# Wait pruning and reordering in a hand-synchronised cross-attention and group-norm kernel: affine split, rounding and softmax-inverse moves, fewer semaphore waits

A Trainium2 kernel in raw Bass, reviewed for correctness before it was run.

## The reference

~~~python
import numpy as np
import jax
import jax.numpy as jnp
def _softmax(x, axis=-1):
    return jax.nn.softmax(x, axis=axis)
def _gelu(x):
    return jax.nn.gelu(x, approximate=True)
def _silu(x):
    return jax.nn.silu(x)
def _sigmoid(x):
    return jax.nn.sigmoid(x)
def _layernorm(x, axis=-1, eps=1e-05):
    m = jnp.mean(x, axis=axis, keepdims=True)
    v = jnp.var(x, axis=axis, keepdims=True)
    return (x - m) / jnp.sqrt(v + eps)
def _scatter_add(tgt, idx, src, axis=0):
    return tgt.at[idx].add(src)
def _segment_sum(src, seg, n):
    return jax.ops.segment_sum(src, seg, n)
kernel_name = 'mk_xattn_seq_d1_seqx_r4_5ea32c'
def setup_inputs(seed: int=0):
    np.random.seed(seed)
    _w = jnp.asarray
    def _rec_inputs():
        import jax
        import jax.numpy as jnp
        _rk = jax.random.key(seed)
        x = -0.000125 + 0.9999 * jax.random.normal(jax.random.fold_in(_rk, 1), (32, 128, 1024), jnp.float32)
        _lenS = 128 - jax.random.randint(jax.random.fold_in(_rk, 7), (32,), 0, max(1, 128 // 4) + 1, jnp.int32)
        _lenS2 = 128 - jax.random.randint(jax.random.fold_in(_rk, 8), (32,), 0, max(1, 128 // 4) + 1, jnp.int32)
        _ctx_4096P = jax.random.normal(jax.random.fold_in(_rk, 11), (32, 16, 1024), jnp.float32)
        _ctx_4096c = jax.random.dirichlet(jax.random.fold_in(_rk, 511), 0.3 * jnp.ones((16,), jnp.float32), (32, 128))
        _ctx_4096t = jnp.einsum('bsk,bkd->bsd', _ctx_4096c, _ctx_4096P)
        _ctx_4096t = _ctx_4096t * jax.lax.rsqrt(jnp.mean(jnp.square(_ctx_4096t)) + 1e-12) * 0.953939
        ctx_4096 = -1.52775e-05 + 0.999936 * (_ctx_4096t + 0.3 * jax.random.normal(jax.random.fold_in(_rk, 611), (32, 128, 1024), jnp.float32))
        return (x, ctx_4096)
    x, ctx_4096 = _rec_inputs()
    def _L0_xattn_setup():
        import jax, jax.numpy as jnp
        import numpy as np
        NUM_HEADS = 8
        EPS = 1e-05
        def _conv1x1(W, b, t):
            return jnp.einsum('oc,bcl->bol', W, t) + b[None, :, None]
        key = jax.random.key(seed)
        ks = jax.random.split(key, 12)
        B, C, E, L = (16, 128, 128, 1024)
        s = lambda k, shape, sc=1.0: jax.random.normal(k, shape, dtype=jnp.float32) * sc
        return {'x': s(ks[0], (B, E, L)), 'y': s(ks[1], (B, C, L)), 'Wq': s(ks[2], (E, C), 0.02), 'bq': jnp.zeros((E,), jnp.float32), 'Wk': s(ks[3], (E, C), 0.02), 'bk': jnp.zeros((E,), jnp.float32), 'Wv': s(ks[4], (E, E), 0.02), 'bv': jnp.zeros((E,), jnp.float32), 'Wo': s(ks[5], (E, E), 0.02), 'bo': jnp.zeros((E,), jnp.float32), 'gn_w': jnp.ones((E,), jnp.float32), 'gn_b': jnp.zeros((E,), jnp.float32)}
    _L0_xattn_all = _L0_xattn_setup()
    _L0_xattn_in = {k: v for k, v in _L0_xattn_all.items() if k in ('Wq', 'bq', 'Wk', 'bk', 'Wv', 'bv', 'Wo', 'bo', 'gn_w', 'gn_b')}
    del _L0_xattn_all
    return {'x': x, 'ctx_4096': ctx_4096, 'L0_xattn_Wq': _L0_xattn_in['Wq'], 'L0_xattn_bq': _L0_xattn_in['bq'], 'L0_xattn_Wk': _L0_xattn_in['Wk'], 'L0_xattn_bk': _L0_xattn_in['bk'], 'L0_xattn_Wv': _L0_xattn_in['Wv'], 'L0_xattn_bv': _L0_xattn_in['bv'], 'L0_xattn_Wo': _L0_xattn_in['Wo'], 'L0_xattn_bo': _L0_xattn_in['bo'], 'L0_xattn_gn_w': _L0_xattn_in['gn_w'], 'L0_xattn_gn_b': _L0_xattn_in['gn_b']}
def reference(x, ctx_4096, L0_xattn_Wq, L0_xattn_bq, L0_xattn_Wk, L0_xattn_bk, L0_xattn_Wv, L0_xattn_bv, L0_xattn_Wo, L0_xattn_bo, L0_xattn_gn_w, L0_xattn_gn_b):
    import jax
    import jax.numpy as jnp
    def _L0_xattn_ref(x, y, Wq, bq, Wk, bk, Wv, bv, Wo, bo, gn_w, gn_b):
        import jax, jax.numpy as jnp
        import numpy as np
        NUM_HEADS = 8
        EPS = 1e-05
        def _conv1x1(W, b, t):
            return jnp.einsum('oc,bcl->bol', W, t) + b[None, :, None]
        B, E, Lx = x.shape
        H = NUM_HEADS
        Dh = E // H
        q = _conv1x1(Wq, bq, y).reshape(B, H, Dh, -1)
        k = _conv1x1(Wk, bk, y).reshape(B, H, Dh, -1)
        v = _conv1x1(Wv, bv, x).reshape(B, H, Dh, Lx)
        scores = jnp.einsum('bhdl,bhel->bhde', q, k) / jnp.sqrt(jnp.float32(E))
        attn = jax.nn.softmax(scores, axis=-1)
        out = jnp.einsum('bhde,bhel->bhdl', attn, v).reshape(B, E, Lx)
        o = _conv1x1(Wo, bo, out) + x
        mu = jnp.mean(o, axis=(1, 2), keepdims=True)
        var = jnp.var(o, axis=(1, 2), keepdims=True)
        o_hat = (o - mu) * jax.lax.rsqrt(var + EPS)
        return o_hat * gn_w[None, :, None] + gn_b[None, :, None]
    x = _L0_xattn_ref(x, ctx_4096, L0_xattn_Wq, L0_xattn_bq, L0_xattn_Wk, L0_xattn_bk, L0_xattn_Wv, L0_xattn_bv, L0_xattn_Wo, L0_xattn_bo, L0_xattn_gn_w, L0_xattn_gn_b)
    return x
_drawn_inputs = setup_inputs
def setup_inputs(seed=0):
    import zlib
    import numpy as np
    out = dict(_drawn_inputs(seed))
    spreads = {'L0_xattn_bq': (0.0, 0.575),
     'L0_xattn_bk': (0.0, 0.575),
     'L0_xattn_bv': (0.0, 0.678),
     'L0_xattn_bo': (0.0, 0.1),
     'L0_xattn_gn_w': (1.0, 0.2),
     'L0_xattn_gn_b': (0.0, 0.1)}
    factors = {'ctx_4096': 4.089, 'L0_xattn_Wq': 2.903, 'L0_xattn_Wk': 2.724}
    for name, (base, spread) in spreads.items():
        noise = np.random.default_rng([zlib.crc32(name.encode()), seed]).standard_normal(out[name].shape)
        drawn = base * np.exp(spread * noise) if base else spread * noise
        out[name] = jnp.asarray(drawn.astype(out[name].dtype))
    for name, factor in factors.items():
        out[name] = (out[name] * factor).astype(out[name].dtype)
    return out
~~~

## The kernel before

This version passed the check below.

~~~python
from contextlib import ExitStack
import concourse.bass as bass
from concourse import mybir
ALU = mybir.AluOpType
ACT = mybir.ActivationFunctionType
F32 = mybir.dt.float32
F32R = mybir.dt.float32r
HEADS = 8
EPS = 1e-5
OFF_HEAD = 1e30
SLOTS = 4
LAGS = 5
EARLY = 2
WARM_UP = 8
FILL = 1
def xattn_groupnorm_kernel(nc, x, yT, weights, biases, columns, out):
    B, E, L = x.shape
    C = yT.shape[2]
    P = 128
    assert E == P and C == P and L % (4 * P) == 0 and B % SLOTS == 0
    DH = E // HEADS
    CH = L // P
    HALF = L // 2
    HCH = CH // 2
    HL = 2 * C + 2
    SCALE = float(E) ** -0.5
    with ExitStack() as ctx:
        def sb(name, shape, dt=F32):
            return ctx.enter_context(nc.sbuf_tensor(name, shape, dt))
        def ps(name, shape, dt=F32):
            return ctx.enter_context(nc.psum_tensor(name, shape, dt))
        def sem(name):
            return ctx.enter_context(nc.semaphore(name))
        y_sb = sb("y_sb", [P, SLOTS, CH, C])
        x_sb = sb("x_sb", [P, SLOTS, L])
        out_sb = sb("out_sb", [P, SLOTS, L])
        hl_sb = sb("hl_sb", [P, SLOTS, CH, HL], F32R)
        lsuma = sb("lsuma", [P, CH // 4, C])
        lsumb = sb("lsumb", [P, CH // 4, C])
        lsum2 = sb("lsum2", [P, CH // 4, C])
        lsum = sb("lsum", [P, 2, C], F32R)
        b2_sb = sb("b2_sb", [P, 2, C], F32R)
        g_sb = sb("g_sb", [P, 2, C])
        s_sb = sb("s_sb", [P, 2])
        high_sb = sb("high_sb", [P, EARLY])
        p_sb = sb("p_sb", [P, 2, E])
        sbk_sb = sb("sbk_sb", [P, 2, E])
        sc_sb = sb("sc_sb", [P, 2, E])
        a_sb = sb("a_sb", [P, 2, E])
        r_sb = sb("r_sb", [P, 2, E])
        m_sb = sb("m_sb", [P, 2, E + 1])
        smin = sb("smin", [P, 2])
        zsum = sb("zsum", [P, 2])
        zinv = sb("zinv", [P, 2])
        bn = sb("bn", [P, 2, 2, 6])
        mv = sb("mv", [P, 2, 2])
        colsum = sb("colsum", [P, 2])
        st_in = sb("st_in", [P, 2, 3])
        cp = sb("cp", [P, 2])
        nvar = sb("nvar", [P, 2])
        veps = sb("veps", [P, 2])
        rstd = sb("rstd", [P, 2])
        wshift = sb("wshift", [P, 2])
        gain = sb("gain", [P, 3])
        shift = sb("shift", [P, 3])
        w_in = sb("w_in", [P, 4, P])
        wkT, woT, wv = w_in[:, 1, :], w_in[:, 2, :], w_in[:, 3, :]
        wqT = sb("wqT", [P, P])
        ident = sb("ident", [P, P + 1])
        ident_r = sb("ident_r", [P, P], F32R)
        onesn = sb("onesn", [P, P])
        ones_r = sb("ones_r", [P, 2], F32R)
        mask = sb("mask", [P, HEADS, DH])
        diag = sb("diag", [P, 2, E])
        bqB = sb("bqB", [P, E])
        bkB = sb("bkB", [P, E])
        bq_col = sb("bq_col", [P, 1])
        k0 = sb("k0", [P, E])
        cols = sb("cols", [P, 6])
        bq_raw, bk_raw, bv, bo, gn_w, gn_b = cols[:, 0:1], cols[:, 1:2], cols[:, 2:3], cols[:, 3:4], cols[:, 4:5], cols[:, 5:6]
        nhalf = sb("nhalf", [P, 1])
        warm = sb("warm", [P, 1])
        g_ps = ps("g_ps", [P, 512])
        ps_ps = ps("ps_ps", [P, 4, P])
        rm_ps = ps("rm_ps", [P, 512])
        st_ps = ps("st_ps", [P, 512])
        o_ps = ps("o_ps", [P, 2, L])
        row_ps = rm_ps[:, 0:2 * E].rearrange("p (v e) -> p v e", v=2)
        p_ps, sc_ps, r_ps, m_ps = ps_ps[:, 0, :], ps_ps[:, 1, :], rm_ps[:, 0:P], rm_ps[:, 256:256 + E + 1]
        s_ps = g_ps[:, 2 * C:2 * C + 1]
        early_ps = st_ps[:, 4:4 + 2 * EARLY]
        o_last = [g_ps[:, :], ps_ps[:, :, :].rearrange("p a b -> p (a b)")]
        y_in = [sem(f"y_in{k}") for k in range(SLOTS)]
        x_in = [sem(f"x_in{k}") for k in range(SLOTS)]
        out_done = [sem(f"out_done{k}") for k in range(SLOTS)]
        w_loaded = sem("w_loaded")
        c_loaded = sem("c_loaded")
        const_pool = sem("const_pool")
        const_dve = sem("const_dve")
        rows_ready = sem("rows_ready")
        bq_copied = sem("bq_copied")
        bk_copied = sem("bk_copied")
        wq_scaled = sem("wq_scaled")
        k0_ready = sem("k0_ready")
        h_ready = sem("h_ready")
        l_ready = sem("l_ready")
        lsuma_ready = sem("lsuma_ready")
        lsumb_ready = sem("lsumb_ready")
        lsum2_ready = sem("lsum2_ready")
        lsum_ready = sem("lsum_ready")
        hl_ready = sem("hl_ready")
        b2_copied = sem("b2_copied")
        g_ready = sem("g_ready")
        g_copied = sem("g_copied")
        s_copied = sem("s_copied")
        high_copied = sem("high_copied")
        low_ready = sem("low_ready")
        p_ready = sem("p_ready")
        p_copied = sem("p_copied")
        sbk_ready = sem("sbk_ready")
        sc_ready = sem("sc_ready")
        smin_ready = sem("smin_ready")
        exp_done = sem("exp_done")
        zinv_ready = sem("zinv_ready")
        a_ready = sem("a_ready")
        r_ready = sem("r_ready")
        r_copied = sem("r_copied")
        m_ready = sem("m_ready")
        m_copied = sem("m_copied")
        o_ready = sem("o_ready")
        bn_done = sem("bn_done")
        mv_ready = sem("mv_ready")
        pivot_ready = sem("pivot_ready")
        dev_ready = sem("dev_ready")
        q_ready = sem("q_ready")
        st_ready = sem("st_ready")
        nvar_ready = sem("nvar_ready")
        veps_ready = sem("veps_ready")
        rstd_ready = sem("rstd_ready")
        wshift_ready = sem("wshift_ready")
        affine_ready = sem("affine_ready")
        affine_dve = sem("affine_dve")
        normed = sem("normed")
        normed_dve = sem("normed_dve")
        LAST = B - 1
        def live(b):
            return 0 <= b < B
        def loads(b):
            return 16 * (b // SLOTS + 1)
        def batch(dram, b):
            return dram[bass.ds(b, 1)].rearrange("a p l -> p (a l)")
        def half_of(half):
            return slice(half * HALF, (half + 1) * HALF)
        def o_half(b, half):
            return o_last[half] if b == LAST else o_ps[:, b % 2, half_of(half)]
        block = ctx.enter_context(nc.Block())
        @block.sync
        def _(sp):
            def load_y(b):
                if not live(b):
                    return
                if b >= SLOTS:
                    sp.wait_ge(l_ready, 2 * (b - SLOTS + 1))
                sp.dma_start(y_sb[:, b % SLOTS, :, :].rearrange("p j c -> p (j c)"),
                             yT[bass.ds(b, 1)].rearrange("a (p j) c -> p (a j c)", p=P)).then_inc(y_in[b % SLOTS], 16)
            def load_x(b):
                if not live(b):
                    return
                if b >= SLOTS:
                    sp.wait_ge(o_ready, 2 * (b - SLOTS + 1))
                sp.dma_start(x_sb[:, b % SLOTS, :], batch(x, b)).then_inc(x_in[b % SLOTS], 16)
            def store(b):
                if not live(b):
                    return
                if b == LAST:
                    sp.wait_ge(normed_dve, 1)
                    sp.dma_start(batch(out, b)[:, half_of(1)], out_sb[:, b % SLOTS, half_of(1)]).then_inc(out_done[b % SLOTS], 16)
                    return
                sp.wait_ge(normed, b + 1)
                sp.dma_start(batch(out, b), out_sb[:, b % SLOTS, :]).then_inc(out_done[b % SLOTS], 16)
            for b in range(SLOTS):
                load_y(b)
            for t in range(B + LAGS):
                if t >= 1:
                    load_y(t + SLOTS - 1)
                load_x(t)
                store(t - 5)
            for k in range(SLOTS):
                sp.wait_ge(out_done[k], 16 * (B // SLOTS + (k == LAST % SLOTS)))
        @block.gpsimd
        def _(pool):
            nc.gpsimd.memset(nhalf[:, :], -0.5).then_inc(const_pool, 1)
            nc.gpsimd.memset(ident[:, 0:P], 0.0).then_inc(const_pool, 1)
            nc.gpsimd.memset(mask[:, :, :], 0.0).then_inc(const_pool, 1)
            pool.wait_ge(const_pool, 3)
            nc.gpsimd.affine_select(out=ident[:, 0:P], in_=ident[:, 0:P], compare_op=ALU.not_equal, fill=1.0,
                                    base=0, pattern=[[-1, P]], channel_multiplier=1).then_inc(const_pool, 1)
            nc.gpsimd.affine_select(out=mask[:, :, :], in_=mask[:, :, :], compare_op=ALU.is_ge, fill=OFF_HEAD,
                                    base=0, pattern=[[-DH, HEADS], [0, DH]], channel_multiplier=1).then_inc(const_pool, 1)
            pool.wait_ge(const_pool, 5)
            nc.gpsimd.affine_select(out=mask[:, :, :], in_=mask[:, :, :], compare_op=ALU.is_ge, fill=OFF_HEAD,
                                    base=DH - 1, pattern=[[DH, HEADS], [0, DH]], channel_multiplier=-1).then_inc(const_pool, 1)
            def low(b, half):
                return hl_sb[:, b % SLOTS, half * HCH:(half + 1) * HCH, C:2 * C].bitcast(F32)
            def fold_first(b):
                if not EARLY <= b < B:
                    return
                n = b - EARLY
                pool.wait_ge(l_ready, 2 * b + 1)
                if n >= 1:
                    pool.wait_ge(lsum2_ready, n)
                part = low(b, 0)
                nc.gpsimd.tensor_tensor(lsuma[:, :, :], part[:, 0:HCH // 2, :], part[:, HCH // 2:HCH, :],
                                        ALU.add).then_inc(lsuma_ready, 1)
            def fold_second(b):
                if not EARLY <= b < B:
                    return
                n = b - EARLY
                pool.wait_ge(l_ready, 2 * b + 2)
                if n >= 1:
                    pool.wait_ge(lsum2_ready, n)
                part = low(b, 1)
                nc.gpsimd.tensor_tensor(lsumb[:, :, :], part[:, 0:HCH // 2, :], part[:, HCH // 2:HCH, :],
                                        ALU.add).then_inc(lsumb_ready, 1)
            def fold_sum(b):
                if not EARLY <= b < B:
                    return
                n = b - EARLY
                pool.wait_ge(lsuma_ready, n + 1)
                pool.wait_ge(lsumb_ready, n + 1)
                if n >= 1:
                    pool.wait_ge(lsum_ready, n)
                nc.gpsimd.tensor_tensor(lsum2[:, :, :], lsuma[:, :, :], lsumb[:, :, :], ALU.add).then_inc(lsum2_ready, 1)
            def fold_last(b):
                if not EARLY <= b < B:
                    return
                n = b - EARLY
                pool.wait_ge(lsum2_ready, n + 1)
                if n >= 2:
                    pool.wait_ge(g_ready, b - 1)
                nc.gpsimd.tensor_tensor(lsum[:, b % 2, :], lsum2[:, 0, :], lsum2[:, 1, :], ALU.add).then_inc(lsum_ready, 1)
            def inverse_deviation(b):
                if not live(b):
                    return
                pool.wait_ge(veps_ready, b + 1)
                if b >= 2:
                    pool.wait_ge(affine_ready, b - 1)
                nc.gpsimd.tensor_tensor(rstd[:, b % 2:b % 2 + 1], veps[:, b % 2:b % 2 + 1], nhalf[:, :], ALU.pow).then_inc(rstd_ready, 1)
            fold_second(2)
            fold_first(2)
            fold_sum(2)
            fold_last(2)
            fold_first(3)
            for t in range(4, B + LAGS):
                inverse_deviation(t - 5)
                fold_second(t - 1)
                fold_sum(t - 1)
                fold_last(t - 1)
                fold_first(t)
        @block.scalar
        def _(act):
            act.wait_ge(const_pool, 1)
            nc.scalar.activation(warm[:, :], nhalf[:, :], ACT.Exp)
            act.dma_start(cols[:, :], columns).then_inc(c_loaded, 16)
            act.dma_start(w_in[:, :, :].rearrange("p w c -> p (w c)"), weights).then_inc(w_loaded, 16)
            def round_half(b, half):
                if not live(b):
                    return
                if half == 0:
                    act.wait_ge(y_in[b % SLOTS], loads(b))
                    if b >= SLOTS:
                        act.wait_ge(g_ready, b - SLOTS + 1)
                chunks = slice(half * HCH, (half + 1) * HCH)
                nc.scalar.copy(hl_sb[:, b % SLOTS, chunks, 0:C], y_sb[:, b % SLOTS, chunks, :]).then_inc(h_ready, 1)
            def bias_rows():
                act.wait_ge(rows_ready, 1)
                nc.scalar.copy(bqB[:, :], row_ps[:, 0, :]).then_inc(bq_copied, 1)
                nc.scalar.copy(bkB[:, :], row_ps[:, 1, :]).then_inc(bk_copied, 1)
            def copy_cross(b):
                if not live(b):
                    return
                act.wait_ge(hl_ready, b + 1)
                if b >= 2:
                    act.wait_ge(g_copied, b - 1)
                nc.scalar.copy(b2_sb[:, b % 2, :], g_ps[:, C:2 * C]).then_inc(b2_copied, 1)
            def scale_bk(b):
                if not live(b):
                    return
                if b == 0:
                    act.wait_ge(bk_copied, 1)
                act.wait_ge(s_copied, b + 1)
                if b >= 2:
                    act.wait_ge(sc_ready, b - 1)
                nc.scalar.mul(sbk_sb[:, b % 2, :], bkB[:, :], s_sb[:, b % 2:b % 2 + 1]).then_inc(sbk_ready, 1)
            def exponential(b):
                if not live(b):
                    return
                act.wait_ge(smin_ready, b + 1)
                if b >= 2:
                    act.wait_ge(r_ready, b - 1)
                nc.scalar.activation(a_sb[:, b % 2, :], sc_sb[:, b % 2, :], ACT.Exp, bias=smin[:, b % 2:b % 2 + 1], scale=-1.0,
                                     accum_out=zsum[:, b % 2:b % 2 + 1]).then_inc(exp_done, 1)
            def normalise(b):
                if not live(b):
                    return
                act.wait_ge(zinv_ready, b + 1)
                nc.scalar.mul(a_sb[:, b % 2, :], a_sb[:, b % 2, :], zinv[:, b % 2:b % 2 + 1]).then_inc(a_ready, 1)
            def copy_r(b):
                if not live(b):
                    return
                act.wait_ge(r_ready, b + 1)
                if b >= 2:
                    act.wait_ge(m_ready, b - 1)
                nc.scalar.copy(r_sb[:, b % 2, :], r_ps).then_inc(r_copied, 1)
            def gain_and_shift(b):
                if not 0 <= b < LAST:
                    return
                if b == 0:
                    act.wait_ge(c_loaded, 16)
                act.wait_ge(rstd_ready, b + 1)
                nc.scalar.mul(gain[:, b % 2:b % 2 + 1], gn_w, rstd[:, b % 2:b % 2 + 1])
                act.wait_ge(wshift_ready, b + 1)
                nc.scalar.activation(shift[:, b % 2:b % 2 + 1], wshift[:, b % 2:b % 2 + 1], ACT.Identity,
                                     bias=gn_b, scale=rstd[:, b % 2:b % 2 + 1]).then_inc(affine_ready, 1)
            def output(b):
                if not live(b):
                    return
                if b >= SLOTS:
                    act.wait_ge(out_done[b % SLOTS], loads(b - SLOTS))
                if b == LAST:
                    act.wait_ge(affine_dve, 1)
                    nc.scalar.activation(out_sb[:, b % SLOTS, half_of(0)], o_half(b, 0), ACT.Identity,
                                         bias=shift[:, 2:3], scale=gain[:, 2:3]).then_inc(normed, 1)
                    act.wait_ge(normed, B)
                    act.dma_start(batch(out, b)[:, half_of(0)], out_sb[:, b % SLOTS, half_of(0)]).then_inc(out_done[b % SLOTS], 16)
                    return
                act.wait_ge(affine_ready, b + 1)
                nc.scalar.activation(out_sb[:, b % SLOTS, :], o_ps[:, b % 2, :], ACT.Identity,
                                     bias=shift[:, b % 2:b % 2 + 1], scale=gain[:, b % 2:b % 2 + 1]).then_inc(normed, 1)
            round_half(0, 0)
            round_half(0, 1)
            bias_rows()
            round_half(1, 0)
            copy_cross(0)
            round_half(1, 1)
            round_half(2, 0)
            round_half(2, 1)
            scale_bk(0)
            round_half(3, 0)
            copy_cross(1)
            round_half(3, 1)
            exponential(0)
            normalise(0)
            scale_bk(1)
            copy_r(0)
            copy_cross(2)
            for t in range(4, B):
                exponential(t - 3)
                normalise(t - 3)
                gain_and_shift(t - 5)
                scale_bk(t - 2)
                copy_r(t - 3)
                round_half(t, 0)
                output(t - 5)
                copy_cross(t - 1)
                round_half(t, 1)
            b = LAST
            exponential(b - 2)
            normalise(b - 2)
            scale_bk(b - 1)
            gain_and_shift(b - 4)
            copy_r(b - 2)
            output(b - 4)
            exponential(b - 1)
            copy_cross(b)
            normalise(b - 1)
            scale_bk(b)
            copy_r(b - 1)
            gain_and_shift(b - 3)
            output(b - 3)
            exponential(b)
            normalise(b)
            copy_r(b)
            gain_and_shift(b - 2)
            output(b - 2)
            gain_and_shift(b - 1)
            output(b - 1)
            output(b)
        @block.vector
        def _(dve):
            nc.vector.memset(onesn[:, :], -1.0 / E).then_inc(const_dve, 1)
            nc.vector.memset(ones_r[:, :].bitcast(F32), 1.0).then_inc(const_dve, 1)
            nc.vector.memset(hl_sb[:, :, :, 2 * C:HL].bitcast(F32), 1.0).then_inc(const_dve, 1)
            dve.wait_ge(const_pool, 6)
            nc.vector.tensor_copy(ident_r[:, :], ident[:, 0:P]).then_inc(const_dve, 1)
            dve.wait_ge(c_loaded, 16)
            nc.vector.tensor_scalar(diag[:, 0, :], ident[:, 0:P], bq_raw, SCALE * E, ALU.mult, ALU.mult).then_inc(const_dve, 1)
            nc.vector.tensor_scalar(diag[:, 1, :], ident[:, 0:P], bk_raw, -float(E), ALU.mult, ALU.mult).then_inc(const_dve, 1)
            nc.vector.tensor_scalar(bq_col[:, :], bq_raw, -SCALE * L, None, ALU.mult).then_inc(const_dve, 1)
            def rest_half(b, half):
                if not live(b):
                    return
                chunks = slice(half * HCH, (half + 1) * HCH)
                dve.wait_ge(h_ready, 2 * b + 1 + half)
                nc.vector.tensor_tensor(hl_sb[:, b % SLOTS, chunks, C:2 * C], y_sb[:, b % SLOTS, chunks, :],
                                        hl_sb[:, b % SLOTS, chunks, 0:C].bitcast(F32), ALU.subtract).then_inc(l_ready, 1)
            def scale_wq():
                dve.wait_ge(w_loaded, 16)
                nc.vector.tensor_scalar(wqT[:, :], w_in[:, 0, :], -SCALE, None, ALU.mult).then_inc(wq_scaled, 1)
            def mask_and_bias():
                dve.wait_ge(bk_copied, 1)
                dve.wait_ge(const_dve, 7)
                nc.vector.scalar_tensor_tensor(out=k0[:, :], in0=bkB[:, :], scalar=bq_col[:, :],
                                               in1=mask[:, :, :].rearrange("p h d -> p (h d)"),
                                               op0=ALU.mult, op1=ALU.add).then_inc(k0_ready, 1)
            def add_gram(b):
                if not live(b):
                    return
                dve.wait_ge(g_ready, b + 1)
                if b >= 2:
                    dve.wait_ge(p_ready, b - 1)
                nc.vector.tensor_tensor(g_sb[:, b % 2, :], g_ps[:, 0:C], b2_sb[:, b % 2, :].bitcast(F32), ALU.add).then_inc(g_copied, 1)
            def copy_sum(b):
                if not live(b):
                    return
                dve.wait_ge(g_ready, b + 1)
                if b >= 2:
                    dve.wait_ge(sbk_ready, b - 1)
                if b < EARLY:
                    dve.wait_ge(high_copied, b + 1)
                    dve.wait_ge(low_ready, b + 1)
                    nc.vector.tensor_tensor(s_sb[:, b % 2:b % 2 + 1], early_ps[:, 2 * b:2 * b + 1], high_sb[:, b:b + 1],
                                            ALU.add).then_inc(s_copied, 1)
                else:
                    nc.vector.tensor_copy(s_sb[:, b % 2:b % 2 + 1], s_ps).then_inc(s_copied, 1)
            def copy_high_sum(b):
                dve.wait_ge(g_ready, b + 1)
                nc.vector.tensor_copy(high_sb[:, b:b + 1], s_ps).then_inc(high_copied, 1)
            def add_query_bias(b):
                if not live(b):
                    return
                if b == 0:
                    dve.wait_ge(bq_copied, 1)
                dve.wait_ge(s_copied, b + 1)
                dve.wait_ge(p_ready, b + 1)
                if b >= 2:
                    dve.wait_ge(sc_ready, b - 1)
                nc.vector.scalar_tensor_tensor(out=p_sb[:, b % 2, :], in0=bqB[:, :], scalar=s_sb[:, b % 2:b % 2 + 1],
                                               in1=p_ps, op0=ALU.mult, op1=ALU.add).then_inc(p_copied, 1)
            def minimum(b):
                if not live(b):
                    return
                if b == 0:
                    dve.wait_ge(k0_ready, 1)
                if b >= 2:
                    dve.wait_ge(exp_done, b - 1)
                dve.wait_ge(sc_ready, b + 1)
                nc.vector.tensor_tensor_reduce(out=sc_sb[:, b % 2, :], in0=sc_ps, in1=k0[:, :], scale=1.0,
                                               scalar=3e38, op0=ALU.add, op1=ALU.min,
                                               accum_out=smin[:, b % 2:b % 2 + 1]).then_inc(smin_ready, 1)
            def invert_sum(b):
                if not live(b):
                    return
                dve.wait_ge(exp_done, b + 1)
                nc.vector.reciprocal(zinv[:, b % 2:b % 2 + 1], zsum[:, b % 2:b % 2 + 1]).then_inc(zinv_ready, 1)
            def fold_matrix(b):
                if not live(b):
                    return
                dve.wait_ge(m_ready, b + 1)
                nc.vector.tensor_tensor_reduce(out=m_sb[:, b % 2, 0:E], in0=m_ps[:, 0:E], in1=ident[:, 0:P], scale=1.0,
                                               scalar=0.0, op0=ALU.add, op1=ALU.add, accum_out=colsum[:, b % 2:b % 2 + 1])
                nc.vector.tensor_tensor(m_sb[:, b % 2, E:E + 1], m_ps[:, E:E + 1], bo, ALU.add).then_inc(m_copied, 1)
            def pivot_column(b):
                if not live(b):
                    return
                dve.wait_ge(x_in[b % SLOTS], loads(b))
                dve.wait_ge(m_copied, b + 1)
                nc.vector.scalar_tensor_tensor(out=st_in[:, (b + 1) % 2, 2:3], in0=colsum[:, b % 2:b % 2 + 1],
                                               scalar=x_sb[:, b % SLOTS, 0:1], in1=m_sb[:, b % 2, E:E + 1],
                                               op0=ALU.mult, op1=ALU.add).then_inc(pivot_ready, 1)
            def statistics_of(b, half):
                if not live(b):
                    return
                dve.wait_ge(o_ready, 2 * b + 1 + half)
                nc.vector.bn_stats(bn[:, b % 2, half, :], o_half(b, half)).then_inc(bn_done, 1)
            def aggregate(b):
                if not live(b):
                    return
                dve.wait_ge(bn_done, 2 * b + 2)
                nc.vector.bn_aggr(mv[:, b % 2, :], bn[:, b % 2, :, :].rearrange("p a b -> p (a b)")).then_inc(mv_ready, 1)
            def deviation(b):
                if not live(b):
                    return
                dve.wait_ge(mv_ready, b + 1)
                nc.vector.tensor_tensor(st_in[:, b % 2, 0:1], mv[:, b % 2, 0:1], cp[:, b % 2:b % 2 + 1], ALU.add).then_inc(dev_ready, 1)
            def square(b):
                if not live(b):
                    return
                dve.wait_ge(dev_ready, b + 1)
                nc.vector.tensor_scalar(st_in[:, b % 2, 1:2], st_in[:, b % 2, 0:1], st_in[:, b % 2, 0:1], mv[:, b % 2, 1:2],
                                        ALU.mult, ALU.add).then_inc(q_ready, 1)
            def negative_variance(b):
                if not live(b):
                    return
                dve.wait_ge(st_ready, b + 2)
                nc.vector.tensor_scalar(nvar[:, b % 2:b % 2 + 1], st_ps[:, 0:1], st_ps[:, 0:1], st_ps[:, 1:2],
                                        ALU.mult, ALU.add).then_inc(nvar_ready, 1)
            def shift_by_pivot(b):
                if not live(b):
                    return
                dve.wait_ge(st_ready, b + 1)
                nc.vector.tensor_tensor(cp[:, b % 2:b % 2 + 1], m_sb[:, b % 2, E:E + 1], st_ps[:, 2:3], ALU.add)
            def weighted_shift(b):
                if not live(b):
                    return
                if b >= 2:
                    dve.wait_ge(affine_ready, b - 1)
                dve.wait_ge(st_ready, b + 2)
                nc.vector.scalar_tensor_tensor(out=wshift[:, b % 2:b % 2 + 1], in0=st_ps[:, 0:1], scalar=cp[:, b % 2:b % 2 + 1],
                                               in1=gn_w, op0=ALU.add, op1=ALU.mult).then_inc(wshift_ready, 1)
            def variance(b):
                if not live(b):
                    return
                if b >= LAST - 3:
                    dve.wait_ge(rstd_ready, b - 1)
                dve.wait_ge(nvar_ready, b + 1)
                nc.vector.tensor_scalar(veps[:, b % 2:b % 2 + 1], nvar[:, b % 2:b % 2 + 1], -1.0, EPS,
                                        ALU.mult, ALU.add).then_inc(veps_ready, 1)
            def last_output():
                h = LAST % 2
                dve.wait_ge(rstd_ready, B)
                nc.vector.tensor_tensor(gain[:, 2:3], gn_w, rstd[:, h:h + 1], ALU.mult)
                dve.wait_ge(wshift_ready, B)
                nc.vector.scalar_tensor_tensor(out=shift[:, 2:3], in0=wshift[:, h:h + 1], scalar=rstd[:, h:h + 1],
                                               in1=gn_b, op0=ALU.mult, op1=ALU.add).then_inc(affine_dve, 1)
                dve.wait_ge(out_done[LAST % SLOTS], loads(LAST - SLOTS))
                dve.wait_ge(affine_dve, 1)
                nc.vector.tensor_scalar(out_sb[:, LAST % SLOTS, half_of(1)], o_half(LAST, 1), gain[:, 2:3],
                                        shift[:, 2:3], ALU.mult, ALU.add).then_inc(normed_dve, 1)
            rest_half(0, 0)
            rest_half(0, 1)
            scale_wq()
            mask_and_bias()
            rest_half(1, 0)
            add_gram(0)
            copy_high_sum(0)
            rest_half(1, 1)
            copy_sum(0)
            add_query_bias(0)
            rest_half(2, 0)
            rest_half(2, 1)
            minimum(0)
            add_gram(1)
            copy_high_sum(1)
            invert_sum(0)
            copy_sum(1)
            add_query_bias(1)
            rest_half(3, 0)
            rest_half(3, 1)
            fold_matrix(0)
            pivot_column(0)
            minimum(1)
            shift_by_pivot(0)
            add_gram(2)
            invert_sum(1)
            for t in range(4, B):
                copy_sum(t - 2)
                if t > 4:
                    rest_half(t - 1, 1)
                statistics_of(t - 4, 0)
                statistics_of(t - 4, 1)
                add_query_bias(t - 2)
                aggregate(t - 4)
                deviation(t - 4)
                fold_matrix(t - 3)
                square(t - 4)
                pivot_column(t - 3)
                rest_half(t, 0)
                minimum(t - 2)
                negative_variance(t - 4)
                shift_by_pivot(t - 3)
                weighted_shift(t - 4)
                variance(t - 4)
                add_gram(t - 1)
                invert_sum(t - 2)
            b = LAST
            copy_sum(b - 1)
            statistics_of(b - 3, 0)
            rest_half(b, 1)
            add_query_bias(b - 1)
            statistics_of(b - 3, 1)
            aggregate(b - 3)
            fold_matrix(b - 2)
            minimum(b - 1)
            deviation(b - 3)
            pivot_column(b - 2)
            square(b - 3)
            invert_sum(b - 1)
            negative_variance(b - 3)
            variance(b - 3)
            copy_sum(b)
            weighted_shift(b - 3)
            add_gram(b)
            statistics_of(b - 2, 0)
            add_query_bias(b)
            fold_matrix(b - 1)
            statistics_of(b - 2, 1)
            minimum(b)
            shift_by_pivot(b - 2)
            pivot_column(b - 1)
            invert_sum(b)
            aggregate(b - 2)
            statistics_of(b - 1, 0)
            deviation(b - 2)
            square(b - 2)
            statistics_of(b - 1, 1)
            negative_variance(b - 2)
            variance(b - 2)
            fold_matrix(b)
            shift_by_pivot(b - 1)
            aggregate(b - 1)
            pivot_column(b)
            deviation(b - 1)
            weighted_shift(b - 2)
            square(b - 1)
            statistics_of(b, 0)
            negative_variance(b - 1)
            shift_by_pivot(b)
            weighted_shift(b - 1)
            variance(b - 1)
            statistics_of(b, 1)
            aggregate(b)
            deviation(b)
            square(b)
            negative_variance(b)
            variance(b)
            weighted_shift(b)
            last_output()
        @block.tensor
        def _(pe):
            def product(dst, lhsT, rhs, start=True, stop=True, **more):
                return nc.tensor.matmul(dst, lhsT, rhs, start=start, stop=stop, **more)
            def keep_busy(count):
                for _ in range(count):
                    product(o_ps[:, 1, 0:P], onesn[:, :], onesn[:, :])
            def gram(b, half):
                if not live(b):
                    return
                pe.wait_ge(l_ready, 2 * b + 1 + half)
                if half == 0 and b >= 1:
                    pe.wait_ge(g_copied, b)
                    if b <= EARLY:
                        pe.wait_ge(high_copied, b)
                    else:
                        pe.wait_ge(s_copied, b)
                for c in range(half * HCH, (half + 1) * HCH):
                    mm = product(g_ps[:, 0:HL], hl_sb[:, b % SLOTS, c, 0:C], hl_sb[:, b % SLOTS, c, :],
                                 start=(c == 0), stop=(c == CH - 1))
                if half == 1:
                    mm.then_inc(hl_ready, 1)
            def transpose_cross(b):
                if not live(b):
                    return
                pe.wait_ge(b2_copied, b + 1)
                transposed = product(g_ps[:, 0:C], b2_sb[:, b % 2, :], ident_r[:, :], start=False, skip_group_check=True)
                if b < EARLY:
                    transposed.then_inc(g_ready, 1)
                else:
                    pe.wait_ge(lsum_ready, b - EARLY + 1)
                    product(g_ps[:, 2 * C:HL], lsum[:, b % 2, :], ones_r[:, :], start=False,
                            skip_group_check=True).then_inc(g_ready, 1)
            def low_sum(b, chunks):
                if b >= 1:
                    pe.wait_ge(s_copied, b)
                for c in chunks:
                    low = product(early_ps[:, 2 * b:2 * b + 2], hl_sb[:, b, c, C:2 * C], ones_r[:, :],
                                  start=(c == 0), stop=(c == CH - 1))
                if CH - 1 in chunks:
                    low.then_inc(low_ready, 1)
            def query(b):
                if not live(b):
                    return
                if b == 0:
                    pe.wait_ge(wq_scaled, 1)
                pe.wait_ge(g_copied, b + 1)
                if b >= 1:
                    pe.wait_ge(smin_ready, b)
                product(p_ps, g_sb[:, b % 2, :], wqT[:, :]).then_inc(p_ready, 1)
            def scores(b):
                if not live(b):
                    return
                pe.wait_ge(p_copied, b + 1)
                pe.wait_ge(sbk_ready, b + 1)
                product(sc_ps, p_sb[:, b % 2, :], wkT, stop=False)
                product(sc_ps, wqT[:, :], sbk_sb[:, b % 2, :], start=False).then_inc(sc_ready, 1)
            def softmax_product(b):
                if not live(b):
                    return
                pe.wait_ge(a_ready, b + 1)
                if b >= 1:
                    pe.wait_ge(m_copied, b)
                product(r_ps, a_sb[:, b % 2, :], woT).then_inc(r_ready, 1)
            def value_product(b):
                if not live(b):
                    return
                pe.wait_ge(r_copied, b + 1)
                product(m_ps[:, 0:E], wv, r_sb[:, b % 2, :])
                product(m_ps[:, E:E + 1], r_sb[:, b % 2, :], bv).then_inc(m_ready, 1)
            def input_product(b, half):
                if not live(b):
                    return
                if half == 0:
                    pe.wait_ge(m_copied, b + 1)
                    pe.wait_ge(x_in[b % SLOTS], loads(b))
                    if 2 <= b < LAST:
                        pe.wait_ge(normed, b - 1)
                product(o_half(b, half), m_sb[:, b % 2, 0:E], x_sb[:, b % SLOTS, half_of(half)]).then_inc(o_ready, 1)
            def statistics(b):
                if live(b):
                    pe.wait_ge(q_ready, b + 1)
                if live(b + 1):
                    pe.wait_ge(pivot_ready, b + 2)
                if live(b) or live(b + 1):
                    part = slice(0 if live(b) else 2, 3 if live(b + 1) else 2)
                    product(st_ps[:, part], onesn[:, :], st_in[:, b % 2, part]).then_inc(st_ready, 1)
            pe.wait_ge(const_dve, 1)
            keep_busy(WARM_UP)
            pe.wait_ge(const_dve, 6)
            product(row_ps[:, :, :].rearrange("p v e -> p (v e)"), onesn[:, :],
                    diag[:, :, :].rearrange("p v e -> p (v e)")).then_inc(rows_ready, 1)
            gram(0, 0)
            gram(0, 1)
            low_sum(0, range(0, HCH))
            transpose_cross(0)
            low_sum(0, range(HCH, CH))
            keep_busy(FILL)
            query(0)
            gram(1, 0)
            gram(1, 1)
            scores(0)
            transpose_cross(1)
            low_sum(1, range(0, CH))
            query(1)
            gram(2, 0)
            softmax_product(0)
            gram(2, 1)
            value_product(0)
            scores(1)
            transpose_cross(2)
            statistics(-1)
            for t in range(4, B):
                input_product(t - 4, 0)
                input_product(t - 4, 1)
                softmax_product(t - 3)
                query(t - 2)
                gram(t - 1, 0)
                value_product(t - 3)
                gram(t - 1, 1)
                scores(t - 2)
                statistics(t - 4)
                transpose_cross(t - 1)
            b = LAST
            input_product(b - 3, 0)
            query(b - 1)
            input_product(b - 3, 1)
            softmax_product(b - 2)
            gram(b, 0)
            value_product(b - 2)
            scores(b - 1)
            gram(b, 1)
            input_product(b - 2, 0)
            statistics(b - 3)
            transpose_cross(b)
            softmax_product(b - 1)
            input_product(b - 2, 1)
            query(b)
            value_product(b - 1)
            scores(b)
            input_product(b - 1, 0)
            input_product(b - 1, 1)
            softmax_product(b)
            statistics(b - 2)
            value_product(b)
            input_product(b, 0)
            statistics(b - 1)
            input_product(b, 1)
            statistics(b)
_INS = ['x', 'ctx', 'weights', 'biases', 'columns']
_OUTS = [((32, 128, 1024), 'float32')]
def kernel(x, ctx_4096, L0_xattn_Wq, L0_xattn_bq, L0_xattn_Wk, L0_xattn_bk, L0_xattn_Wv, L0_xattn_bv,
           L0_xattn_Wo, L0_xattn_bo, L0_xattn_gn_w, L0_xattn_gn_b):
    import numpy as _np
    import concourse.bacc as _bacc
    from concourse import mybir as _mybir
    from concourse.bass_utils import run_bass_kernel_spmd as _run
    Wq, Wk, Wv, Wo = (_np.asarray(w) for w in (L0_xattn_Wq, L0_xattn_Wk, L0_xattn_Wv, L0_xattn_Wo))
    laid_out = {
        "x": _np.asarray(x),
        "ctx": _np.swapaxes(_np.asarray(ctx_4096), 1, 2),
        "weights": _np.concatenate([Wq.T, Wk.T, Wo.T, Wv], axis=1),
        "biases": _np.stack([_np.asarray(v) for v in (L0_xattn_bq, L0_xattn_bk)]),
        "columns": _np.stack([_np.asarray(v) for v in (L0_xattn_bq, L0_xattn_bk, L0_xattn_bv, L0_xattn_bo,
                                                       L0_xattn_gn_w, L0_xattn_gn_b)], axis=1),
    }
    nc = _bacc.Bacc("TRN2", target_bir_lowering=False, num_devices=1)
    arrays, args = {}, []
    for name in _INS:
        a = _np.ascontiguousarray(laid_out[name])
        arrays[f"in_{name}_dram"] = a
        args.append(nc.dram_tensor(f"in_{name}_dram", a.shape, _mybir.dt.from_np(a.dtype), kind="ExternalInput").ap())
    for i, (shape, dtype) in enumerate(_OUTS):
        dt = _mybir.dt.from_np(_np.dtype(dtype))
        args.append(nc.dram_tensor(f"out_{i}_dram", shape, dt, kind="ExternalOutput").ap())
    xattn_groupnorm_kernel(nc, *args)
    r = _run(nc, [arrays], core_ids=[0])
    got = tuple(r.results[0][f"out_{i}_dram"] for i in range(len(_OUTS)))
    return got[0]
~~~

## The change

The change shortens the steady-state loop of a 32-batch kernel whose five engines are ordered by explicit semaphores. It splits the gain and shift computation so that the shift reuses the finished gain, moves the rounding of the context and the softmax reciprocal to better places in the ACT and DVE streams, and issues the square in another instruction form. It also removes waits that earlier waits on the same engine, or a chain through another engine, are meant to imply already, and adds a `pivot_ready` wait for the last batch.

~~~diff
--- before.py
+++ after.py
@@ -137,8 +137,9 @@
         nvar_ready = sem("nvar_ready")
         veps_ready = sem("veps_ready")
         rstd_ready = sem("rstd_ready")
         wshift_ready = sem("wshift_ready")
+        gain_ready = sem("gain_ready")
         affine_ready = sem("affine_ready")
         affine_dve = sem("affine_dve")
         normed = sem("normed")
         normed_dve = sem("normed_dve")
@@ -311,18 +312,22 @@
                 act.wait_ge(r_ready, b + 1)
                 if b >= 2:
                     act.wait_ge(m_ready, b - 1)
                 nc.scalar.copy(r_sb[:, b % 2, :], r_ps).then_inc(r_copied, 1)
-            def gain_and_shift(b):
+            def write_gain(b):
                 if not 0 <= b < LAST:
                     return
                 if b == 0:
                     act.wait_ge(c_loaded, 16)
                 act.wait_ge(rstd_ready, b + 1)
-                nc.scalar.mul(gain[:, b % 2:b % 2 + 1], gn_w, rstd[:, b % 2:b % 2 + 1])
+                nc.scalar.mul(gain[:, b % 2:b % 2 + 1], gn_w, rstd[:, b % 2:b % 2 + 1]).then_inc(gain_ready, 1)
+            def write_shift(b):
+                if not 0 <= b < LAST:
+                    return
                 act.wait_ge(wshift_ready, b + 1)
+                act.wait_ge(gain_ready, b + 1)
                 nc.scalar.activation(shift[:, b % 2:b % 2 + 1], wshift[:, b % 2:b % 2 + 1], ACT.Identity,
-                                     bias=gn_b, scale=rstd[:, b % 2:b % 2 + 1]).then_inc(affine_ready, 1)
+                                     bias=gn_b, scale=gain[:, b % 2:b % 2 + 1]).then_inc(affine_ready, 1)
             def output(b):
                 if not live(b):
                     return
                 if b >= SLOTS:
@@ -353,38 +358,44 @@
             normalise(0)
             scale_bk(1)
             copy_r(0)
             copy_cross(2)
+            round_half(4, 0)
             for t in range(4, B):
                 exponential(t - 3)
+                round_half(t, 1)
                 normalise(t - 3)
-                gain_and_shift(t - 5)
+                write_gain(t - 5)
                 scale_bk(t - 2)
                 copy_r(t - 3)
-                round_half(t, 0)
+                write_shift(t - 5)
                 output(t - 5)
                 copy_cross(t - 1)
-                round_half(t, 1)
+                round_half(t + 1, 0)
             b = LAST
             exponential(b - 2)
             normalise(b - 2)
             scale_bk(b - 1)
-            gain_and_shift(b - 4)
+            write_gain(b - 4)
+            write_shift(b - 4)
             copy_r(b - 2)
             output(b - 4)
             exponential(b - 1)
             copy_cross(b)
             normalise(b - 1)
             scale_bk(b)
             copy_r(b - 1)
-            gain_and_shift(b - 3)
+            write_gain(b - 3)
+            write_shift(b - 3)
             output(b - 3)
             exponential(b)
             normalise(b)
             copy_r(b)
-            gain_and_shift(b - 2)
+            write_gain(b - 2)
+            write_shift(b - 2)
             output(b - 2)
-            gain_and_shift(b - 1)
+            write_gain(b - 1)
+            write_shift(b - 1)
             output(b - 1)
             output(b)
         @block.vector
         def _(dve):
@@ -416,15 +427,12 @@
             def add_gram(b):
                 if not live(b):
                     return
                 dve.wait_ge(g_ready, b + 1)
-                if b >= 2:
-                    dve.wait_ge(p_ready, b - 1)
                 nc.vector.tensor_tensor(g_sb[:, b % 2, :], g_ps[:, 0:C], b2_sb[:, b % 2, :].bitcast(F32), ALU.add).then_inc(g_copied, 1)
             def copy_sum(b):
                 if not live(b):
                     return
-                dve.wait_ge(g_ready, b + 1)
                 if b >= 2:
                     dve.wait_ge(sbk_ready, b - 1)
                 if b < EARLY:
                     dve.wait_ge(high_copied, b + 1)
@@ -442,19 +450,15 @@
                 if b == 0:
                     dve.wait_ge(bq_copied, 1)
                 dve.wait_ge(s_copied, b + 1)
                 dve.wait_ge(p_ready, b + 1)
-                if b >= 2:
-                    dve.wait_ge(sc_ready, b - 1)
                 nc.vector.scalar_tensor_tensor(out=p_sb[:, b % 2, :], in0=bqB[:, :], scalar=s_sb[:, b % 2:b % 2 + 1],
                                                in1=p_ps, op0=ALU.mult, op1=ALU.add).then_inc(p_copied, 1)
             def minimum(b):
                 if not live(b):
                     return
                 if b == 0:
                     dve.wait_ge(k0_ready, 1)
-                if b >= 2:
-                    dve.wait_ge(exp_done, b - 1)
                 dve.wait_ge(sc_ready, b + 1)
                 nc.vector.tensor_tensor_reduce(out=sc_sb[:, b % 2, :], in0=sc_ps, in1=k0[:, :], scale=1.0,
                                                scalar=3e38, op0=ALU.add, op1=ALU.min,
                                                accum_out=smin[:, b % 2:b % 2 + 1]).then_inc(smin_ready, 1)
@@ -468,13 +472,13 @@
                     return
                 dve.wait_ge(m_ready, b + 1)
                 nc.vector.tensor_tensor_reduce(out=m_sb[:, b % 2, 0:E], in0=m_ps[:, 0:E], in1=ident[:, 0:P], scale=1.0,
                                                scalar=0.0, op0=ALU.add, op1=ALU.add, accum_out=colsum[:, b % 2:b % 2 + 1])
+                dve.wait_ge(x_in[b % SLOTS], loads(b))
                 nc.vector.tensor_tensor(m_sb[:, b % 2, E:E + 1], m_ps[:, E:E + 1], bo, ALU.add).then_inc(m_copied, 1)
             def pivot_column(b):
                 if not live(b):
                     return
-                dve.wait_ge(x_in[b % SLOTS], loads(b))
                 dve.wait_ge(m_copied, b + 1)
                 nc.vector.scalar_tensor_tensor(out=st_in[:, (b + 1) % 2, 2:3], in0=colsum[:, b % 2:b % 2 + 1],
                                                scalar=x_sb[:, b % SLOTS, 0:1], in1=m_sb[:, b % 2, E:E + 1],
                                                op0=ALU.mult, op1=ALU.add).then_inc(pivot_ready, 1)
@@ -496,10 +500,11 @@
             def square(b):
                 if not live(b):
                     return
                 dve.wait_ge(dev_ready, b + 1)
-                nc.vector.tensor_scalar(st_in[:, b % 2, 1:2], st_in[:, b % 2, 0:1], st_in[:, b % 2, 0:1], mv[:, b % 2, 1:2],
-                                        ALU.mult, ALU.add).then_inc(q_ready, 1)
+                nc.vector.scalar_tensor_tensor(out=st_in[:, b % 2, 1:2], in0=st_in[:, b % 2, 0:1],
+                                               scalar=st_in[:, b % 2, 0:1], in1=mv[:, b % 2, 1:2],
+                                               op0=ALU.mult, op1=ALU.add).then_inc(q_ready, 1)
             def negative_variance(b):
                 if not live(b):
                     return
                 dve.wait_ge(st_ready, b + 2)
@@ -514,11 +519,13 @@
                 if not live(b):
                     return
                 if b >= 2:
                     dve.wait_ge(affine_ready, b - 1)
-                dve.wait_ge(st_ready, b + 2)
-                nc.vector.scalar_tensor_tensor(out=wshift[:, b % 2:b % 2 + 1], in0=st_ps[:, 0:1], scalar=cp[:, b % 2:b % 2 + 1],
-                                               in1=gn_w, op0=ALU.add, op1=ALU.mult).then_inc(wshift_ready, 1)
+                if b == LAST:
+                    nc.vector.scalar_tensor_tensor(out=wshift[:, b % 2:b % 2 + 1], in0=st_ps[:, 0:1], scalar=cp[:, b % 2:b % 2 + 1],
+                                                   in1=gn_w, op0=ALU.add, op1=ALU.mult).then_inc(wshift_ready, 1)
+                    return
+                nc.vector.tensor_tensor(wshift[:, b % 2:b % 2 + 1], st_ps[:, 0:1], cp[:, b % 2:b % 2 + 1], ALU.add).then_inc(wshift_ready, 1)
             def variance(b):
                 if not live(b):
                     return
                 if b >= LAST - 3:
@@ -565,8 +572,9 @@
             invert_sum(1)
             for t in range(4, B):
                 copy_sum(t - 2)
                 if t > 4:
+                    invert_sum(t - 3)
                     rest_half(t - 1, 1)
                 statistics_of(t - 4, 0)
                 statistics_of(t - 4, 1)
                 add_query_bias(t - 2)
@@ -581,11 +589,11 @@
                 shift_by_pivot(t - 3)
                 weighted_shift(t - 4)
                 variance(t - 4)
                 add_gram(t - 1)
-                invert_sum(t - 2)
             b = LAST
             copy_sum(b - 1)
+            invert_sum(b - 2)
             statistics_of(b - 3, 0)
             rest_half(b, 1)
             add_query_bias(b - 1)
             statistics_of(b - 3, 1)
@@ -709,10 +717,10 @@
             def input_product(b, half):
                 if not live(b):
                     return
                 if half == 0:
-                    pe.wait_ge(m_copied, b + 1)
-                    pe.wait_ge(x_in[b % SLOTS], loads(b))
+                    if b == LAST:
+                        pe.wait_ge(pivot_ready, b + 1)
                     if 2 <= b < LAST:
                         pe.wait_ge(normed, b - 1)
                 product(o_half(b, half), m_sb[:, b % 2, 0:E], x_sb[:, b % SLOTS, half_of(half)]).then_inc(o_ready, 1)
             def statistics(b):
~~~

## The check

The check is the build for the chip, then a run in the instruction-level simulator with its race detector on. The run must end, and the outputs must be finite and agree with the reference within bounds. The ways it can end:

A. it passes
B. a data race: two accesses to the same memory (SBUF, PSUM or DRAM) that nothing orders, a PSUM bank conflict among them
C. a semaphore race: a wait that different increments can meet, or an increment or clear that is not ordered with a wait and can change what the wait sees
D. deadlock or hang: instructions wait on each other for ever, whether the build finds the cycle, the simulator stops, or the run times out
E. NaN or inf turns up in an output or on the way
F. wrong values: finite, but they differ from the reference by more than the check allows
G. a read of memory that was never written or still holds another tile's data, or an access out of bounds
H. the build refuses the kernel: no space, an operand or instruction that the hardware rules do not allow, or a check of the builder such as low-precision accumulation
I. the chip stops the program with an error

## The review, before the run

LAST is 31. A removed wait is safe only if another chain covers it on every trip, including the reordered tail.

**Checked and found safe**
- `add_gram` without `p_ready`: `transpose_cross(b)` follows `query(b-2)` on PE, so `g_ready` covers `g_sb`.
- `add_query_bias` without `sc_ready`: `query(b)` follows `scores(b-2)` on PE.
- `minimum` without `exp_done`: `scores(b)` waits for `sbk_ready`, and `scale_bk(b)` follows `exponential(b-2)` on ACT, in the tail too.
- `weighted_shift` without `st_ready`: `negative_variance(b)` always precedes it on DVE with that wait. The next write of the `st_ps` columns needs a later `square`.
- Affine: `(st + cp) * (gn_w * rstd) + gn_b` is the old value. `gain_ready` orders the gain before `write_shift`. Batch 31 keeps the `gn_w` form that `last_output` expects.
- `invert_sum` covers every batch once: 0 and 1 in the prologue, 2 to 28 in the loop, 29 to 31 in the tail.
- `round_half` keeps the order (4,0), (4,1), (5,0) and so on, so the `h_ready` counts hold. `round_half(32,0)` returns at once.
- Deadlock: `rest_half(t,0)` needs the rounding from the end of ACT trip t-1. `normalise(t-3)` needs `invert_sum(t-3)`, which needs only `exponential(t-3)`. `x_in` before `m_copied` depends on `o_ready` of batch b-4. No cycle appears.
- `scalar_tensor_tensor` in `square` has SBUF operands of equal start partition, which is legal.

**`input_product` without `m_copied` and `x_in`**
- In the loop, `statistics(b-1)` has already waited for `pivot_ready` b+1 before `input_product(b)` on PE. `pivot_column(b)` follows the `x_in` wait and `m_copied` on DVE, so those trips are covered.
- The tail is different. PE runs `gram(b, 1)`, `input_product(b - 2, 0)`, `statistics(b - 3)`. With b = 31, `input_product(29,0)` comes before the `pivot_ready` 30 wait.
- Its own remaining wait is `normed` 28, which means `output(27)`. Earlier PE waits reach `p_copied` 31 and `l_ready` 64.
- On DVE, `rest_half(31,1)` and `add_query_bias(30)` both precede `fold_matrix(29)`. Nothing therefore orders the write of `m_sb[:, 1, 0:E]` before the matmul reads it. The slot may still hold batch 27's matrix, and the `x_sb` load is not ordered with PE either.
- `input_product(30,0)` has the same hole. It precedes `softmax_product(31)`, which waits for `m_copied` 31, and `statistics(29)`. The last DVE event PE has seen is `add_query_bias(31)`, directly before `fold_matrix(30)`. `normed` 29 reaches back only to `variance(28)`.
- The new `if b == LAST` wait protects only batch 31.

**`copy_sum` without `g_ready`**
- In the prologue and loop, `add_gram(b)` runs earlier on DVE and waits for `g_ready` b+1.
- The tail has `copy_sum(b)`, `weighted_shift(b - 3)`, `add_gram(b)`, so `copy_sum(31)` runs before the only remaining wait for `g_ready` 32.
- DVE's latest news from PE is `st_ready` 30 from `statistics(28)`, which precedes `transpose_cross(31)`. `exp_done` 31 does not help, because `copy_cross(31)` follows `exponential(30)` on ACT.
- The read of `s_ps` is thus unordered with `product(g_ps[:, 2 * C:HL], lsum...)`, which adds the low part of the sum. `transpose_cross(31)` waits for `b2_copied` and `lsum_ready`, neither of which depends on `copy_sum(31)`.
- It is also a PE write against a DVE read in one PSUM bank, which the Trainium skill's page "PSUM — Partial Sum Buffer" says the hardware does not arbitrate.

The least trustworthy place is the tail: `input_product(29,0)` and `input_product(30,0)` against `fold_matrix`, and `copy_sum(31)` against `transpose_cross(31)`. Stale data there would be finite, so without a race detector the symptom would be wrong values in the last batches, if timing exposed it. The detector should object first.

Chances: A 4%, B 89%, C 1%, D 2%, E 0.5%, F 2%, G 0.5%, H 0.5%, I 0.5%.

Forecast: B

## The result

The version failed with a data race.

~~~text
RaceCondition: Single-core race (core 0)
READ(x_sb) without proper synchronization with prior op WRITE(x_sb) that updates x_in1 to 128, but this READ only waited on x_in1 >= 112. The prior op is SDMA packets on HWDGE queue of SP (qSPDynamicHW) engines 0,1,2,3,4,5,6,7,8,9,10,11,12,13,14,15 (#85 on engine 0).
Prior Instruction I-215 :  SP DMACopy wait:S[o_ready]>=52 out=[dt.float32@x_sb_set+1024:[[4096, 128], [1, 1024]]] in=[dt.float32@in_x_dram_set+3801088:[[1024, 128], [1, 1024]]] queue=qSPDynamicHW mode=Copy oob_is_err=True cce_op=AluOpType.bypass single_packet=False ant_dge_precooked=True  update:S[x_in1]+=16
Current Instruction I-3941 :  PE Matmult wait:S[normed]>=28 out=[dt.float32@o_ps_set+1024:[[2048, 128], [1, 512]]] in=[dt.float32@x_sb_set+1024:[[4096, 128], [1, 512]], dt.float32@m_sb_set+129:[[258, 128], [1, 128]]] start_tensor_calc=True stop_tensor_calc=True tile_size=(128, 128) tile_position=(0, 0)  update:S[o_ready]++1
~~~

## The repair

A later version passed the same check. Against the failing version:

~~~diff
--- before.py
+++ after.py
@@ -606,9 +606,9 @@
             invert_sum(b - 1)
             negative_variance(b - 3)
             variance(b - 3)
+            add_gram(b)
             copy_sum(b)
             weighted_shift(b - 3)
-            add_gram(b)
             statistics_of(b - 2, 0)
             add_query_bias(b)
             fold_matrix(b - 1)
@@ -718,8 +718,9 @@
                 if not live(b):
                     return
                 if half == 0:
-                    if b == LAST:
-                        pe.wait_ge(pivot_ready, b + 1)
+                    if b >= LAST - 2:
+                        pe.wait_ge(m_copied, b + 1)
+                        pe.wait_ge(x_in[b % SLOTS], loads(b))
                     if 2 <= b < LAST:
                         pe.wait_ge(normed, b - 1)
                 product(o_half(b, half), m_sb[:, b % 2, 0:E], x_sb[:, b % SLOTS, half_of(half)]).then_inc(o_ready, 1)
~~~

## Which parts matter

Each of these was run through the same check:

- only the part of the repair at lines 609 to 611 (from `copy_sum(b)`) of the failing version: failed with a data race, as before
- only the part of the repair at lines 721 to 722 (from `if b == LAST:`) of the failing version: failed with a data race ("PsumBankConflict: PSUM bank conflict (core 0): DVE READ(g_ps) and the earlier PE WRITE(g_ps) both use PSUM bank 0, partitions 0-31, and nothing orders them: the earlier instruction is PE instruction #616 and engine DVE is only synchronized with PE instructions through #614. Two engines may not access one 2048-byte PSUM bank within the same 32-partition quadrant at the same time, reads included and whether or not their bytes overlap (here partitions 0-127 on PE and 0-127 on DVE): the bank is one single-ported RAM per partition and the hardware does not ar")

## Why

Two of the removals each leave a hole in the hand-ordered tail. The loop still covers both by the order of its calls.

**First fault: `input_product`.** The change deletes `pe.wait_ge(m_copied, b + 1)` and `pe.wait_ge(x_in[b % SLOTS], loads(b))`. It adds a substitute only under `if b == LAST:`.

In the loop, `statistics(b-1)` runs on PE before `input_product(b)` and waits for `pivot_ready` b+1. On DVE, `pivot_column(b)` comes after the `x_in` wait that moved into `fold_matrix(b)`. The chain therefore holds for batches 0 to 28. The tail breaks it:

- For b = 29, `input_product(b - 2, 0)` stands before `statistics(b - 3)`, which is the call that waits for `pivot_ready` 30.
- For b = 30, `input_product(b - 1, 0)` stands before `statistics(b - 2)`.

The message matches batch 29:

- The matmul waits for `S[normed]>=28`, which is b-1 = 28.
- The load reads DRAM offset 3801088 = 29 × 131072 and waits for `o_ready` 52 = 2 × 26.
- Its completion is `x_in1` = 16 × (29 // 4 + 1) = 128. PE was ordered only after 112, which is `loads(25)`, the slot's previous tenant.

PE has no direct `x_in` wait left, so the 112 reached it through other engines. The same gap leaves `m_sb` unordered: `fold_matrix(29)` follows `rest_half(31,1)` and `add_query_bias(30)`, the last DVE events that PE had waited for. The message names only `x_sb`.

**Second fault: `copy_sum`.** Its `dve.wait_ge(g_ready, b + 1)` was removed. Elsewhere `add_gram(b)` runs first on DVE and carries that wait. In the tail, `copy_sum(b)` stands two calls before `add_gram(b)`.

The second part run shows the result. Counting PE matmuls in code order gives 64 before the loop, 19 in each of 28 trips, and then the tail. Number 614 is `statistics(28)`, and 615 and 616 are the two products of `transpose_cross(31)`. DVE knew PE through #614, from the `st_ready` 30 wait in `negative_variance(28)`. The conflict is the read of `s_ps` against #616, the `lsum` product.

**The repair.** The lines at 721 to 722 restore the `m_copied` and `x_in` waits for batches 29, 30 and 31. They are real waits on the producers. Moving `add_gram(b)` ahead of `copy_sum(b)` makes DVE pass the `g_ready` 32 wait before it reads `s_ps`. Both halves cure the fault and do not merely silence the check.

The part runs show that each half is needed. With only the move, the first race remains "as before". With only the waits, the bank conflict appears.

**Unrelated lines.** The repaired version keeps the affine split, `gain_ready`, the moved `round_half` and `invert_sum`, and the new form of `square`. It also leaves out the waits dropped from `add_gram`, `add_query_bias`, `minimum` and `weighted_shift`. It passes, so none of these is at fault.

**Not settled.** No run isolates batch 30; its hole rests on the code. The `x_in` wait in the repair looks implied by `m_copied`, because `fold_matrix` waits for `x_in` before it signals. A repair with `m_copied` alone is not run. For batch 31 the failing version already had `pivot_ready`, so its change of wait is probably not part of the cure; that is not run either.

## On a chip

Harm is possible but was not measured: PE could multiply by batch 27's matrix or, if the load were late, by batch 25's input, and the last sum could be read without its low part. The Trainium skill's page "PSUM — Partial Sum Buffer" says that a TensorE write meeting a VectorE read in one bank and quadrant raises `PSUM_COLLISION` and can corrupt the read. Whether the timing would expose either fault on a chip rests on nothing shown.

## The review in hindsight

The review forecast B and named both faults at the right calls. The deciding step was to treat the tail apart from the loop: "`input_product(29,0)` comes before the `pivot_ready` 30 wait", after showing that `statistics(b-1)` covers every loop trip. The same method found that `copy_sum(31)` "runs before the only remaining wait for `g_ready` 32". It gave `st_ready` 30 from `statistics(28)` as DVE's latest news from PE, and the second part run agrees with its #614.

One detail is wrong. "`normed` 29 reaches back only to `variance(28)`" stops too early: `output(28)` needs `affine_ready` 29, hence `wshift_ready` 29 from `weighted_shift(28)`, which follows `variance(28)` and `copy_sum(31)` on DVE. The conclusion stands, because `weighted_shift(28)` still precedes `fold_matrix(30)`.

The review led with `m_sb` and mentioned the `x_sb` load second, while the detector named `x_sb`. Both come from the same gap on PE.

## What to carry to other kernels

When a wait is removed because an earlier call on the same engine already implies it, write down that call and check that it comes first at every call site, above all in a hand-ordered tail that permutes the loop. Here both removals held in the loop and failed in the tail. After one race is repaired, check the other removed waits too, since the report named only the first of two independent faults.
